# A change to a kernel

A Trainium2 kernel in raw Bass. Each change is traced through the code before it is run; then its result is given, and at the end why.

## The inputs

From the reference program:

~~~python
kernel_name = 'mk_decoder_postln_d1_seqx_r8_7f6edc'
~~~

The reference program's inputs, by name, type and shape:

~~~text
x: float32 [8, 256, 128]
ctx_1024: float32 [8, 512, 128]
L0_attn_W_DKV: float32 [128, 32]
L0_attn_W_UK: float32 [32, 128]
L0_attn_W_UV: float32 [32, 128]
L0_attn_W_UQ: float32 [128, 128]
L0_attn_W_O: float32 [128, 128]
L0_xattn_w_q: float32 [128, 128]
L0_xattn_w_k: float32 [128, 128]
L0_xattn_w_v: float32 [128, 128]
L0_xattn_w_o: float32 [128, 128]
L0_ffn_Wg: float32 [128, 8]
L0_ffn_W1: float32 [8, 128, 256]
L0_ffn_W2: float32 [8, 256, 128]
~~~

## The kernel

This version passes the check below. Parts that the changes do not touch are left out, as marked.

~~~python
from contextlib import ExitStack
import concourse.bass as bass
from concourse import mybir
F32 = mybir.dt.float32
F32R = mybir.dt.float32r
BF16 = mybir.dt.bfloat16
ALU = mybir.AluOpType
ACT = mybir.ActivationFunctionType
AX = mybir.AxisListType
P = 128
B, T, D = 8, 256, 128
TC = 512
H, HD = 16, 8
E, HID = 8, 256
QT = T // P
NT = B * QT
SCALE = float(HD) ** -0.5
LN_EPS = 1e-5
TOPW_EPS = 1e-8
BT = 4
BLOCKS = NT // BT
GATE_TILES = ((0, 12), (12, 16))
MASKED = -1e30
KV = 512
VW = 32
ROW_M = 4 * HD
class Phase:
# ... lines 28 to 32 left out
        self.G = 4 * batches_per_step
        self.S = B // batches_per_step
# ... lines 35 to 40 left out
        self.at = {"K": (0, 2), "Q": (1, 0), "V": (4, 3)} if causal else {"V": (1, 2), "K": (3, 0), "Q": (3, 2)}
# ... lines 42 to 44 left out
        self.x_before = {}
    def item(self, i, j):
        return i * self.G + (self.item0 + j)
    def units(self, i, j):
        return i * (self.G * self.UN) + (self.unit0 + j * self.UN)
# ... lines 50 to 83 left out
        for after, slot, name in ((2, 3, "ctx_T"), (3, 2, "out_proj"), (4, 3, "x_T")):
# ... lines 85 to 88 left out
    def count(self, i, main, nxt, prev):
        return sum(len(self.events(i, j, hh, main, nxt, prev)) for j in range(self.G) for hh in range(4))
    def x_start(self, i):
# ... lines 92 to 94 left out
        return i * full + (self.x_before[1] - full)
    def slots_of_step(self, i, main, nxt, prev, only=None):
        x, n = self.x_start(i), 0
        for j in range(self.G):
            for hh in range(4):
                evs = []
                for ev in self.events(i, j, hh, main, nxt, prev):
                    evs.append(ev + (x + n,))
                    n += 1
                if only is None or j == only:
                    yield j, hh, evs
def run_steps(eng, first, second, step, prepared=None):
    step(first, -1, False, first, None)
    if prepared:
        prepared()
    step(first, 0, True, first, None)
    with eng.Fori(1, first.S - 1) as i:
        step(first, i, True, first, first)
    step(first, first.S - 1, True, second, first)
    step(second, 0, True, second, first)
    with eng.Fori(1, second.S - 2) as i:
        step(second, i, True, second, second)
    step(second, second.S - 2, True, second, second)
    step(second, second.S - 1, True, None, second)
def count_events(first, second, x):
    for ph, other in ((first, None), (second, first)):
        for i in range(-1 if ph is first else 0, ph.S + (ph is second)):
# ... lines 122 to 124 left out
    return x
def run_blocks(eng, block):
    block(0, True, False)
    with eng.Fori(1, BLOCKS) as tb:
        block(tb, True, True)
    block(BLOCKS, False, True)
def wait(eng, sem, value):
    if not isinstance(value, int) or value > 0:
        eng.wait_ge(sem, value)
def decoder_layer(nc, x_tok_d, kvT_d, wdkvT_d, wuk_d, wuv_d, self_wq_d, self_wo_d,
                  cross_wq_d, cross_wk_d, cross_wv_d, cross_wo_d, wg_d, w1_d, w2_d, out_d):
    SELF = Phase(0, True, T, 2, 3, 0, 0, 0, 0, 0)
    items, units, banks = B * 4, B * 4 * SELF.UN, B * 4 * SELF.MB
    CROSS = Phase(1, False, TC, 1, 2, items, units, banks, SELF.S, B)
    XN = count_events(SELF, CROSS, 1)
    ALL_UNITS, ALL_BANKS = units + B * 4 * CROSS.UN, banks + B * 4 * CROSS.MB
    ctx = ExitStack()
    with ctx:
        def sb(name, shape, dt=F32):
            return ctx.enter_context(nc.sbuf_tensor(name, shape, dt))
        def pb(name, shape):
            return ctx.enter_context(nc.psum_tensor(name, shape, F32))
        def sem(name):
            return ctx.enter_context(nc.semaphore(name))
        x_tok = sb("x_tok", [P, NT, D])
        xT = sb("xT", [P, B * T])
        kvT = sb("kvT", [P, KV])
        w_self = sb("w_self", [P, 4, D])
        w_cross = sb("w_cross", [P, 4, D])
        w_lat = sb("w_lat", [32, 3, D])
        w_gate = sb("w_gate", [P, E])
        w1 = sb("w1", [P, E, HID])
        w1_hi = sb("w1_hi", [P, E * HID], F32R)
        w1_lo = sb("w1_lo", [P, E * HID], F32R)
        w2 = sb("w2", [P, E, 2, D])
# ... lines 160 to 164 left out
        k_stack = sb("k_stack", [P, 8192], F32R)
# ... lines 166 to 193 left out
        x_hi, x_lo = q_stack[:, 0:B * T], q_stack[:, B * T:2 * B * T]
        relu, sq = [probs[:, 0, n:n + 2048].rearrange("p (e c t) -> p e c t", e=2, c=2) for n in (0, 2048)]
        ps_s = pb("ps_s", [P, 2, 1024])
        ps_m = pb("ps_m", [P, 2, 512])
        ps_u = pb("ps_u", [P, 512])
        ps_x = pb("ps_x", [P, 512])
        k_scr = [nc.dram_tensor("k_scr_s", (SELF.S, 4, P, KV), F32).ap(),
                 nc.dram_tensor("k_scr_c", (CROSS.S, 4, P, KV), F32).ap()]
        q_scr = [nc.dram_tensor("q_scr_s", (SELF.S, 4, P, SELF.qcols), F32).ap(),
                 nc.dram_tensor("q_scr_c", (CROSS.S, 4, P, CROSS.qcols), F32).ap()]
        kv_loaded = sem("kv_loaded")
        taken = sem("taken")
        x_loaded = sem("x_loaded")
        lat_loaded = sem("lat_loaded")
        w_loaded = sem("w_loaded")
        ffn_loaded = sem("ffn_loaded")
        init_done = sem("init_done")
        q_stack_zero = sem("q_stack_zero")
        const_done = sem("const_done")
# ... lines 213 to 216 left out
        max_read = sem("max_read")
# ... lines 218 to 223 left out
        x_read = sem("x_read")
# ... lines 225 to 235 left out
        ffn_hi, ffn_lo = sem("ffn_hi"), sem("ffn_lo")
# ... lines 237 to 243 left out
        def apart(eng):
            eng.sem_inc(taken, 1)
        W = {SELF: w_self, CROSS: w_cross}
# ... lines 247 to 249 left out
        def q_view(ph, slot_item, hh, q0=0, q1=T):
            n = (4 * slot_item + hh) * T
            return q_stack[:, n + q0:n + q1]
        block = ctx.enter_context(nc.Block())
        @block.sync
        def _(sp):
            sp.dma_start(w_lat[:, 0, :], wdkvT_d).then_inc(lat_loaded, 16)
            sp.dma_start(w_lat[:, 1, :], wuk_d).then_inc(lat_loaded, 16)
            sp.dma_start(w_lat[:, 2, :], wuv_d).then_inc(lat_loaded, 16)
            sp.dma_start(kvT[:, :], kvT_d[0]).then_inc(kv_loaded, 16)
            def step(ph, i, main, nxt, prev, only=None):
                for j, hh, evs in ph.slots_of_step(i, main, nxt, prev, only):
                    for name, eph, ei, arg, x in evs:
                        if name == "max_T":
                            sp.wait_ge(x_read, x + 1)
                            c = (arg % eph.G) * 4 * T
                            sp.dma_start(q_stack[ROW_M:ROW_M + 1, c:c + 4 * T].bitcast(F32),
                                         mx_row[:, arg % 2, :].bitcast(F32)).then_inc(mx_loaded[arg % 2], 16)
                        if name in ("K", "Q"):
                            sp.wait_ge(x_read, x + 1)
                            apart(sp)
                            scr = (k_scr if name == "K" else q_scr)[eph.n][ei + arg]
                            parts, cols = (k_parts, KV) if name == "K" else (q_parts, eph.qcols)
                            order = "(rep hl) p k -> rep p hl k" if name == "K" else "(hl rep) p k -> rep p hl k"
                            dst = scr.rearrange(order, rep=2)
                            for rep in range(2):
                                sp.dma_start(dst[rep], parts[:, :, 0:cols].bitcast(F32))\
                                  .then_inc(k_spilled if name == "K" else q_spilled, 16)
                        if name == "V" and not (eph is CROSS and isinstance(ei, int) and ei + arg == CROSS.S - 1):
                            sp.wait_ge(x_full, x + 1)
                            apart(sp)
                            sp.dma_start(kvT[:, :], kvT_d[ei + (arg + eph.step0 + 1)]).then_inc(kv_loaded, 16)
                    if nxt and (j, hh) in ph.load_at:
                        slot = ph.load_at.index((j, hh))
                        nph, ni = (ph, i + 1) if nxt is ph else (nxt, 0)
                        if main:
                            sp.wait_ge(qk_done, ph.units(i, (slot + 1) * (ph.G // ph.slots)))
                            apart(sp)
                        elif slot == 0:
                            sp.wait_ge(const_done, 1)
                            sp.wait_ge(q_stack_zero, 1)
                        if slot == 0:
                            sp.wait_ge(k_spilled, (i + (2 + ph.step0)) * 32)
                            sp.wait_ge(q_spilled, (i + (2 + ph.step0)) * 32)
                            apart(sp)
                        for scr, stack, width in ((k_scr, k_stack, nph.keys), (q_scr, q_stack, T)):
                            if nph is SELF:
                                bb, h0 = slot // 2, (slot % 2) * 8
                                cols = 8 * width
                                src = scr[0][ni].rearrange("r (d h) k -> (r d) h k", d=HD)\
                                    [:, h0:h0 + 8, bb * width:(bb + 1) * width]
                            else:
                                cols = 4 * width
                                src = scr[1][ni, :, 32 * slot:32 * slot + 32, :]\
                                    .rearrange("r (d h) k -> r d (h k)", d=HD)
                            sp.dma_start(stack[0:4 * HD, slot * cols:(slot + 1) * cols].bitcast(F32), src)\
                              .then_inc(stack_loaded[nph.n][slot], 16)
            run_steps(sp, SELF, CROSS, step)
            out_v = out_d.rearrange("(b t p) d -> b p t d", t=4, p=P)
            with sp.Fori(0, 4) as tb:
                sp.wait_ge(fin_done, tb * 4 + 4)
                apart(sp)
                sp.dma_start(out_v[tb], res[:, :, :]).then_inc(stored, 16)
            sp.wait_ge(stored, 16 * 4)
        @block.gpsimd
        def _(pool):
            pool.memset(ident[:, :], 0.0).then_inc(init_done, 1)
            pool.memset(ident_b[:, :], 0.0).then_inc(init_done, 1)
            pool.memset(mask_b[:, :], 0.0).then_inc(init_done, 1)
            pool.memset(k_stack[:, :].bitcast(F32), 0.0).then_inc(init_done, 1)
            pool.memset(v_aug[:, :, :, :].rearrange("p a b c -> p (a b c)"), 0.0).then_inc(init_done, 1)
            pool.wait_ge(init_done, 5)
            for m in (ident, ident_b):
                pool.affine_select(out=m[:, :], in_=m[:, :], compare_op=ALU.not_equal, fill=1.0, base=0,
                                   pattern=[[-1, P]], channel_multiplier=1).then_inc(init_done, 1)
            pool.affine_select(out=mask_b[:, :], in_=mask_b[:, :], compare_op=ALU.is_ge, fill=MASKED, base=0,
                               pattern=[[-1, P]], channel_multiplier=1).then_inc(init_done, 1)
            pool.memset(v_aug[:, :, :, HD:HD + 1].rearrange("p a b c -> p (a b c)"), 1.0).then_inc(init_done, 1)
            pool.memset(gp[:, :, E:2 * E], -1.0).then_inc(init_done, 1)
            pool.memset(minus_half[:, :], -0.5).then_inc(init_done, 1)
            pool.wait_ge(init_done, 11)
            pool.memset(k_stack[ROW_M:ROW_M + 1, :].bitcast(F32), -1.0).then_inc(init_done, 1)
            pool.wait_ge(init_done, 12)
            pool.memset(top[:, :, :], -1.0).then_inc(const_done, 1)
            def inv_std(tiles, chain, base):
                apart(pool)
                pool.tensor_scalar(rstd[:, 0:tiles], mv[:, 0:tiles, 1], LN_EPS, 1.0, ALU.add, ALU.mult)\
                    .then_inc(chain, 1)
                pool.wait_ge(chain, base + 1)
                pool.tensor_tensor(rstd[:, 0:tiles], rstd[:, 0:tiles], minus_half[:, 0:tiles], ALU.pow)\
                    .then_inc(chain, 1)
                pool.wait_ge(chain, base + 2)
                apart(pool)
            def step(ph, i, main, nxt, prev, only=None):
                for j in range(ph.G) if only is None else (only,):
                    w = ph.item(i, j)
                    if j == 0 and main:
                        pool.wait_ge(x_read, ph.x_start(i))
                        wait(pool, pv_done, w)
                        apart(pool)
                        pool.tensor_scalar(v_aug[:, :, :, 0:HD],
                                           v_new[:, :, :].rearrange("p c (h d) -> p c h d", d=HD),
                                           1.0, 0.0, ALU.mult, ALU.add).then_inc(v_spread, 1)
                        pool.wait_ge(v_spread, i + (ph.step0 + 1))
                    if main and ph.causal:
                        pool.wait_ge(exp_done, ph.units(i, j + 1))
                        apart(pool)
                        pr = probs[:, j % 2, 0:2048].rearrange("p (b q) -> p b q", q=256)[:, :, 0:P]
                        pool.affine_select(out=pr, in_=pr, compare_op=ALU.is_ge, fill=0.0, base=0,
                                           pattern=[[0, 8], [1, P]], channel_multiplier=-1)\
                            .then_inc(masked, 1)
                    last = ph.earlier(i, j, 3, main, prev)
                    if last and last[2] % 4 == 3:
                        bph, bi, bj = last
                        bn = bi * bph.bps + (bph.batch0 + bj // 4)
                        pool.wait_ge(mv_ready, bn + 1)
                        inv_std(QT, rstd_chain, bn * 2)
                    if main:
                        pool.wait_ge(qk_done, ph.units(i, j + 1))
                        apart(pool)
                        if ph.causal:
                            pool.wait_ge(masked, w + 1)
                            apart(pool)
                        c = j * 4 * T
                        pool.memset(q_stack[ROW_M:ROW_M + 1, c:c + 4 * T].bitcast(F32), 0.0).then_inc(q_row_zero, 1)
                        pool.wait_ge(q_row_zero, w + 1)
            run_steps(pool, SELF, CROSS, step)
            def block_(tb, main, prev):
                for e in range(E if main else 2):
                    if main:
                        pool.wait_ge(relu_done, tb * (2 * E) + (2 * e + 1))
                        wait(pool, y_done, tb * E + (e - 1))
                        pool.tensor_tensor(sq[:, e % 2, 0, :], relu[:, e % 2, 0, :], relu[:, e % 2, 0, :],
                                           ALU.mult).then_inc(sq_done[0], 1)
                    if e == 1 and prev:
                        pool.wait_ge(fin_mv, tb * BT)
                        inv_std(BT, fin_rstd, tb * 2 - 2)
                    if isinstance(tb, int) and main and e < CROSS.G:
                        step(CROSS, CROSS.S, False, None, CROSS, e)
            run_blocks(pool, block_)
        @block.scalar
        def _(act):
            def copy(out, in_):
                return nc.scalar.activation(out, in_, ACT.Copy)
            act.dma_start(w_self[:, 0, :], self_wq_d).then_inc(w_loaded, 16)
            act.dma_start(w_self[:, 3, :], self_wo_d).then_inc(w_loaded, 16)
            act.dma_start(x_tok[:, :, :], x_tok_d.rearrange("(t p) d -> p t d", p=P)).then_inc(x_loaded, 16)
            for n, d in enumerate((cross_wq_d, cross_wk_d, cross_wv_d, cross_wo_d)):
                act.dma_start(w_cross[:, n, :], d).then_inc(w_loaded, 16)
            act.dma_start(w_gate[:, :], wg_d).then_inc(ffn_loaded, 16)
            act.dma_start(w1[:, :, :], w1_d).then_inc(ffn_loaded, 16)
            act.dma_start(w2[:, :, :, :], w2_d).then_inc(ffn_loaded, 16)
            act.wait_ge(x_full, 1)
            copy(w_self[:, 1:3, :].rearrange("p a b -> p (a b)"), ps_x[:, 0:2 * D]).then_inc(x_read, 1)
            def step(ph, i, main, nxt, prev, only=None):
                for j, hh, evs in ph.slots_of_step(i, main, nxt, prev, only):
                    w = ph.item(i, j)
                    if main and hh % ph.UH == 0:
                        u = hh // ph.UH
                        act.wait_ge(qk_done, ph.units(i, j) + (u + 1))
                        if hh == 0:
                            wait(act, pv_done, w - 1)
                        if ph.causal:
                            nc.scalar.activation(
                                probs[:, j % 2, u * 1024:u * 1024 + 1024]
                                .rearrange("p (h c) -> p h c", h=2)[:, :, 0:384],
                                ps_s[:, u % 2, :].rearrange("p (h c) -> p h c", h=2)[:, :, 0:384],
                                ACT.Exp, scale=SCALE).then_inc(exp_done, 1)
                        else:
                            nc.scalar.activation(probs[:, j % 2, hh * 1024:hh * 1024 + 1024], ps_s[:, u % 2, :],
                                                 ACT.Exp, scale=SCALE).then_inc(exp_done, 1)
                    if hh == 3 and ph.earlier(i, j, 1, main, prev):
                        act.wait_ge(pv_done, w)
                        wait(act, u_turned, w - 1)
                        copy(u_sb[:, :], ps_u[:, 0:T]).then_inc(u_read, 1)
                    for name, eph, ei, arg, x in evs:
                        if name in ("max_T", "K", "Q", "V", "ctx_T", "x_T"):
                            act.wait_ge(x_full, x + 1)
                        if name == "max_T":
                            copy(mx_row[:, arg % 2, :], ps_x[0:4, 0:T]).then_inc(x_read, 1)
                        if name == "K":
                            wait(act, k_spilled, ei * 32 + 32 * (arg + eph.step0))
                            copy(k_parts[:, 0, :], ps_x[:, 0:KV]).then_inc(k_hi, 1)
                        if name == "Q":
                            wait(act, q_spilled, ei * 32 + 32 * (arg + eph.step0))
                            copy(q_parts[:, 0, 0:eph.qcols], ps_x[:, 0:eph.qcols]).then_inc(q_hi, 1)
                        if name == "V":
                            wait(act, v_spread, ei + (arg + eph.step0))
                            copy(v_new[:, :, :].rearrange("p c n -> p (c n)"), ps_x[:, 0:KV]).then_inc(x_read, 1)
                        if name == "ctx_T":
                            copy(ctxT[:, :], ps_x[:, 0:T]).then_inc(x_read, 1)
                        if name == "x_T":
                            b = ei * eph.bps + arg // 4
                            copy(x_tok[:, bass.ds(b * QT, QT), :], xn[:, :, :])
                            copy(xT[:, bass.ds(b * T, T)], ps_x[:, 0:T]).then_inc(x_read, 1)
            def split_w1():
                act.wait_ge(ffn_loaded, 48)
                copy(w1_hi[:, :], w1[:, :, :].rearrange("p e n -> p (e n)")).then_inc(ffn_hi, 1)
            run_steps(act, SELF, CROSS, step, split_w1)
            act.wait_ge(qk_done, ALL_UNITS)
            act.wait_ge(max_done, ALL_BANKS)
            act.wait_ge(q_row_zero, 2 * items)
            copy(x_hi[:, 0:512], xT[:, 0:512]).then_inc(ffn_hi, 1)
            def gate_exp(part):
                t0, t1 = GATE_TILES[part]
                act.wait_ge(lt_sub, part + 1)
                nc.scalar.activation(lexp[:, t0:t1, :], lsub[:, t0:t1, :], ACT.Exp).then_inc(lt_exp, 1)
            def block_(tb, main, prev):
                for e in range(E if main else 0):
                    for c in range(2):
                        act.wait_ge(h_done, tb * (2 * E) + (2 * e + c + 1))
                        wait(act, sq_done[c], tb * E + (e - 1))
                        nc.scalar.activation(relu[:, e % 2, c, :], ps_s[:, e % 2, 512 * c:512 * c + 512],
                                             ACT.Relu).then_inc(relu_done, 1)
                    if isinstance(tb, int) and e in (0, 5):
                        gate_exp(e // 5)
                    if isinstance(tb, int) and main and e < CROSS.G:
                        step(CROSS, CROSS.S, False, None, CROSS, e)
                    if isinstance(tb, int) and e == 4:
                        act.wait_ge(x_read, XN)
                        copy(x_hi[:, 512:2048], xT[:, 512:2048]).then_inc(ffn_hi, 1)
            run_blocks(act, block_)
        @block.vector
        def _(dve):
            v = nc.vector
            v.memset(q_stack[:, :].bitcast(F32), 0.0).then_inc(q_stack_zero, 1)
            dve.wait_ge(x_loaded, 16)
            def moments(y, tiles, chain, base, done):
                for t in range(tiles):
                    v.bn_stats(stats[:, t, :], y[:, t, :]).then_inc(chain, 1)
                dve.wait_ge(chain, base + tiles)
                apart(dve)
                for t in range(tiles):
                    done(t, v.bn_aggr(mv[:, t, :], stats[:, t, :]))
            def normalise(y, out, tiles, done):
                apart(dve)
                for t in range(tiles):
                    v.tensor_scalar(out[:, t, :], y[:, t, :], mv[:, t, 0:1], rstd[:, t:t + 1],
                                    ALU.subtract, ALU.mult).then_inc(done, 1)
# ... lines 489 to 494 left out
                o = ctxn[:, :, 32 * g:32 * g + 32].rearrange("p t (h c) -> p t h c", c=HD)
                v.tensor_tensor(o, u[:, :, :, 0:HD], rden[:, :, :, None].broadcast_to([P, QT, 4, HD]),
                                ALU.mult).then_inc(u_divided, 1)
            def step(ph, i, main, nxt, prev, only=None):
                for j, hh, evs in ph.slots_of_step(i, main, nxt, prev, only):
                    w = ph.item(i, j)
                    t_item = ph.later(i, j, 0, main, nxt)
                    if t_item:
                        tph, ti, tj = t_item
                        if tph.causal:
                            dve.wait_ge(max_done, tph.banks(ti, tj) + (hh + 1))
                            v.tensor_reduce(out=mx[:, tj % 2, 0, hh:hh + 1], in_=ps_m[:, hh % 2, 0:P],
                                            axis=AX.X, op=ALU.max)
                            v.tensor_reduce(out=mx[:, tj % 2, 1, hh:hh + 1], in_=ps_m[:, hh % 2, P:3 * P],
                                            axis=AX.X, op=ALU.max).then_inc(max_read, 1)
                        else:
                            dve.wait_ge(max_done, tph.banks(ti, tj) + (2 * hh + 1))
                            v.tensor_reduce(out=mx[:, tj % 2, 0, hh:hh + 1], in_=ps_m[:, 0, :],
                                            axis=AX.X, op=ALU.max).then_inc(max_read, 1)
                    two_ago = ph.earlier(i, j, 2, main, prev)
                    if hh == 0 and two_ago:
                        divide(w, two_ago)
                    if t_item and not tph.causal:
                        dve.wait_ge(max_done, tph.banks(ti, tj) + (2 * hh + 2))
                        v.tensor_reduce(out=mx[:, tj % 2, 1, hh:hh + 1], in_=ps_m[:, 1, :],
                                        axis=AX.X, op=ALU.max).then_inc(max_read, 1)
                    last = ph.earlier(i, j, 4, main, prev)
                    if hh == 2 and last and last[2] % 4 == 3:
                        bph, bi, bj = last
                        dve.wait_ge(rstd_chain, bi * (2 * bph.bps) + 2 * (bph.batch0 + bj // 4 + 1))
                        normalise(y_sb, xn, QT, x_new)
                    for name, eph, ei, arg, x in evs:
                        if name in ("K", "Q"):
                            dve.wait_ge(k_hi if name == "K" else q_hi, ei + (arg + eph.step0 + 1))
                            parts, cols = (k_parts, KV) if name == "K" else (q_parts, eph.qcols)
                            v.tensor_tensor(parts[:, 1, 0:cols], ps_x[:, 0:cols],
                                            parts[:, 0, 0:cols].bitcast(F32), ALU.subtract).then_inc(x_read, 1)
                        if name == "out_proj":
                            dve.wait_ge(x_full, x + 1)
                            b = ei * eph.bps + arg // 4
                            bn = ei * eph.bps + (eph.batch0 + arg // 4)
                            wait(dve, x_new, bn * QT)
                            v.tensor_tensor(y_sb[:, 0:QT, :],
                                            ps_x[:, 0:T].rearrange("p (t d) -> p t d", t=QT),
                                            x_tok[:, bass.ds(b * QT, QT), :], ALU.add).then_inc(x_read, 1)
                            dve.wait_ge(x_read, x + 1)
                            def done(t, ins):
                                if t == QT - 1:
                                    ins.then_inc(mv_ready, 1)
                            moments(y_sb, QT, ln_chain, bn * QT, done)
            def split_w1():
                dve.wait_ge(ffn_hi, 1)
                v.tensor_tensor(w1_lo[:, :], w1[:, :, :].rearrange("p e n -> p (e n)"),
                                w1_hi[:, :].bitcast(F32), ALU.subtract).then_inc(ffn_lo, 1)
            run_steps(dve, SELF, CROSS, step, split_w1)
            dve.wait_ge(ffn_hi, 2)
            v.tensor_tensor(x_lo[:, 0:512], xT[:, 0:512], x_hi[:, 0:512].bitcast(F32),
                            ALU.subtract).then_inc(ffn_lo, 1)
            def gate(part, count):
                t0, t1 = GATE_TILES[part]
                n = t1 - t0
                def link(ins, more=0):
                    nonlocal count
                    count += 1 + more
                    ins.then_inc(gate_chain, 1)
                    dve.wait_ge(gate_chain, count)
                    apart(dve)
                dve.wait_ge(lt_done, part + 1)
                lt = (ps_m[:, 0, 0:n * E] if part == 0 else ps_u[:, 0:n * E]).rearrange("p (t e) -> p t e", e=E)
                link(v.tensor_reduce(out=lmax[:, t0:t1], in_=lt, axis=AX.X, op=ALU.max))
                v.tensor_tensor(lsub[:, t0:t1, :], lt, lmax[:, t0:t1, None].broadcast_to([P, n, E]),
                                ALU.subtract).then_inc(lt_sub, 1)
                dve.wait_ge(lt_exp, part + 1)
                link(v.tensor_reduce(out=lsum[:, t0:t1], in_=lexp[:, t0:t1, :], axis=AX.X, op=ALU.add))
                link(v.reciprocal(lrec[:, t0:t1], lsum[:, t0:t1]))
                link(v.tensor_tensor(gp[:, t0:t1, 0:E], lexp[:, t0:t1, :],
                                     lrec[:, t0:t1, None].broadcast_to([P, n, E]), ALU.mult))
                for t in range(t0, t1 - 1):
                    v.max(out=rest[:, t, 0:E], in_=gp[:, t, 0:E]).then_inc(gate_chain, 1)
                link(v.max(out=rest[:, t1 - 1, 0:E], in_=gp[:, t1 - 1, 0:E]), n - 1)
                link(v.tensor_copy(top[:, t0:t1, 0:2], rest[:, t0:t1, 0:2]))
                link(v.scalar_tensor_tensor(lsum[:, t0:t1], top[:, t0:t1, 0], TOPW_EPS, top[:, t0:t1, 1],
                                            op0=ALU.add, op1=ALU.add))
                v.reciprocal(lrec[:, t0:t1], lsum[:, t0:t1]).then_inc(gate_chain, 1)
                for t in range(t0, t1 - 1):
                    v.match_replace(out=rest[:, t, :], in_to_replace=top[:, t, :], in_values=gp[:, t, :],
                                    imm_value=0.0).then_inc(gate_chain, 1)
                link(v.match_replace(out=rest[:, t1 - 1, :], in_to_replace=top[:, t1 - 1, :],
                                     in_values=gp[:, t1 - 1, :], imm_value=0.0), n)
                link(v.tensor_tensor(comb[:, t0:t1, :], gp[:, t0:t1, 0:E], rest[:, t0:t1, 0:E], ALU.subtract))
                v.tensor_tensor(comb[:, t0:t1, :], comb[:, t0:t1, :],
                                lrec[:, t0:t1, None].broadcast_to([P, n, E]), ALU.mult).then_inc(comb_ready, 1)
                return count
            def block_(tb, main, prev):
                for e in range(E if main else 2):
# ... lines 590 to 614 left out
                            v.scalar_tensor_tensor(acc[:, a, t, :], ps_m[:, a, t * D:(t + 1) * D],
                                                   comb_b[:, t, ex:ex + 1], src, op0=ALU.mult, op1=ALU.add)\
                                .then_inc(acc_chain, 1)
                    if isinstance(tb, int) and main and e == 4:
                        dve.wait_ge(ffn_hi, 3)
                        v.tensor_tensor(x_lo[:, 512:2048], xT[:, 512:2048], x_hi[:, 512:2048].bitcast(F32),
                                        ALU.subtract).then_inc(ffn_lo, 1)
                        gate(1, links)
                    if e == 1 and prev:
                        dve.wait_ge(acc_chain, tb * (BT * E))
                        def done(t, ins):
                            ins.then_inc(fin_mv, 1)
                        moments(acc[:, 1], BT, fin_chain, tb * BT - BT, done)
                    if prev and e == (2 if main else 1):
                        dve.wait_ge(fin_rstd, tb * 2)
                        wait(dve, stored, tb * 16 - 16)
                        normalise(acc[:, 1], res, BT, fin_done)
                    if isinstance(tb, int) and main and e < CROSS.G:
                        step(CROSS, CROSS.S, False, None, CROSS, e)
            links = gate(0, 0)
            run_blocks(dve, block_)
        @block.tensor
        def _(pe):
            mm = nc.tensor.matmul
            pe.wait_ge(lat_loaded, 48)
            for n in range(2):
                last = mm(ps_x[:, n * D:(n + 1) * D], w_lat[:, 0, :], w_lat[:, 1 + n, :], start=True, stop=True)
            last.then_inc(x_full, 1)
            pe.wait_ge(const_done, 1)
            def step(ph, i, main, nxt, prev, only=None):
                for j, hh, evs in ph.slots_of_step(i, main, nxt, prev, only):
                    w = ph.item(i, j)
# ... lines 647 to 660 left out
                    if t_item:
                        tph, ti, tj = t_item
                        local = tj % tph.G
                        if hh == 0:
                            pe.wait_ge(stack_loaded[tph.n][local // (tph.G // tph.slots)],
                                       ti * 32 + 32 * (tj // tph.G + 1))
                            before = SELF.G if isinstance(ti, int) and ti + tj // tph.G == 0 else tph.G
                            wait(pe, q_row_zero, tph.item(ti, tj) + (1 - before))
                        kv = k_view(tph, local, hh)
                        if tph.causal:
                            wait(pe, max_read, tph.banks(ti, tj) + (hh - 1))
                            m = ps_m[:, hh % 2, 0:512].rearrange("p (b q) -> p b q", q=256)[:, :, 0:P]
                            mm(ps_m[:, hh % 2, 0:P], q_view(tph, local, hh, 0, P), kv[:, 0:P],
# ... lines 674 to 713 left out
                    for name, eph, ei, arg, x in evs:
                        wait(pe, x_read, x)
                        if name == "max_T":
                            pe.wait_ge(max_read, eph.banks(ei, arg + 1))
                            for t in range(QT):
                                last = nc.tensor.transpose(ps_x[0:4, t * P:(t + 1) * P], mx[:, arg % 2, t, :],
                                                           ident[:, :])
                        if name == "K":
                            pe.wait_ge(kv_loaded, ei * 16 + 16 * (arg + eph.step0 + 1))
                            last = mm(ps_x[:, 0:KV], W[eph][:, 1, :], kvT[:, :], start=True, stop=True)
                        if name == "Q":
                            if eph is SELF:
                                if isinstance(ei, int) and ei < 0:
                                    pe.wait_ge(w_loaded, 16 * 6)
                                src = kvT[:, :]
                            elif isinstance(ei, int):
                                src = xT[:, (ei + arg) * T:(ei + arg + 1) * T]
# ... lines 731 to 750 left out
            run_steps(pe, SELF, CROSS, step)
            def logits(part, out):
                t0, t1 = GATE_TILES[part]
                for t in range(t0, t1):
                    last = mm(out[:, (t - t0) * E:(t - t0 + 1) * E], xT[:, t * P:(t + 1) * P], w_gate[:, :],
                              start=True, stop=True)
                last.then_inc(lt_done, 1)
            pe.wait_ge(ffn_loaded, 48)
            pe.wait_ge(x_read, CROSS.x_before[CROSS.S])
            pe.wait_ge(max_read, ALL_BANKS)
            logits(0, ps_m[:, 0, :])
            pe.wait_ge(exp_done, ALL_UNITS)
            def block_(tb, main, prev):
                for e in range(E if main else 2):
                    if main:
                        for c in range(2):
                            if isinstance(tb, int):
                                toks_hi, toks_lo = (x[:, tb * 512:tb * 512 + 512] for x in (x_hi, x_lo))
                                if (tb, e, c) == (0, 0, 0):
                                    pe.wait_ge(ffn_lo, 2)
                            else:
                                toks_hi, toks_lo = (x[:, bass.ds(tb * 512, 512)] for x in (x_hi, x_lo))
# ... lines 773 to 788 left out
                                last = mm(ps_m[:, a, t * D:(t + 1) * D], sq[:, a, c, t * P:(t + 1) * P],
                                          w2[:, ex, c, :], start=(c == 0), stop=(c == 1))
                        last.then_inc(y_done, 1)
                    if isinstance(tb, int) and main and e < CROSS.G:
                        step(CROSS, CROSS.S, False, None, CROSS, e)
                    if isinstance(tb, int) and main and e == CROSS.G:
                        pe.wait_ge(x_read, XN)
                        pe.wait_ge(u_divided, 2 * items)
                        logits(1, ps_u[:, :])
                    if isinstance(tb, int) and main and e == E - 1:
                        pe.wait_ge(ffn_lo, 3)
            run_blocks(pe, block_)
def kernel(x, ctx_1024, L0_attn_W_DKV, L0_attn_W_UK, L0_attn_W_UV, L0_attn_W_UQ, L0_attn_W_O,
           L0_xattn_w_q, L0_xattn_w_k, L0_xattn_w_v, L0_xattn_w_o, L0_ffn_Wg, L0_ffn_W1, L0_ffn_W2):
    import numpy as np
    import concourse.bacc as bacc
    from concourse.bass_utils import run_bass_kernel_spmd
    a = {n: np.asarray(v) for n, v in locals().items() if n[0] in "xcL"}
    x, ctx_kv = a["x"], a["ctx_1024"]
    by_dim = np.arange(D).reshape(H, HD).T.reshape(-1)
    by_group = np.arange(D).reshape(4, 4, HD).transpose(0, 2, 1).reshape(-1)
    kvT = np.concatenate([x.reshape(B // 2, KV, D).transpose(0, 2, 1), ctx_kv.transpose(0, 2, 1)])
    arrays = {
        "x_tok": x.reshape(B * T, D),
        "kvT": kvT,
        "wdkvT": a["L0_attn_W_DKV"].T,
        "wuk": a["L0_attn_W_UK"][:, by_dim],
        "wuv": a["L0_attn_W_UV"],
        "self_wq": a["L0_attn_W_UQ"][:, by_dim],
        "self_wo": a["L0_attn_W_O"],
        "cross_wq": a["L0_xattn_w_q"].T[:, by_group],
        "cross_wk": a["L0_xattn_w_k"].T[:, by_group],
        "cross_wv": a["L0_xattn_w_v"].T,
        "cross_wo": a["L0_xattn_w_o"].T,
        "wg": a["L0_ffn_Wg"],
        "w1": a["L0_ffn_W1"].transpose(1, 0, 2),
        "w2": a["L0_ffn_W2"].reshape(E, 2, P, D).transpose(2, 0, 1, 3),
    }
    arrays = {f"{n}_dram": np.ascontiguousarray(v) for n, v in arrays.items()}
    nc = bacc.Bacc("TRN2", target_bir_lowering=False, num_devices=1)
    args = [nc.dram_tensor(n, v.shape, mybir.dt.from_np(v.dtype), kind="ExternalInput").ap()
            for n, v in arrays.items()]
    out = nc.dram_tensor("out_dram", (B * T, D), F32, kind="ExternalOutput").ap()
    decoder_layer(nc, *args, out)
    r = run_bass_kernel_spmd(nc, [arrays], core_ids=[0])
    return r.results[0]["out_dram"].reshape(B, T, D)
~~~

## The check

Each version is built for the chip and then run in the instruction-level simulator with its race detector on. The run must end, and the outputs must be finite and agree with the reference within bounds. A version can fail by a data race, a semaphore race, a deadlock, NaN or inf, wrong values, a read of memory that it has not written, or a refusal by the build. The simulator fills memory that was never written with NaN and refuses most reads of bytes that still belong to an earlier tile.

## Change 1, to the kernel above

~~~diff
--- before.py
+++ after.py
@@ -19,6 +19,7 @@
 TOPW_EPS = 1e-8
 BT = 4
 BLOCKS = NT // BT
+REST_AT = (0, 1, 3, 5)
 GATE_TILES = ((0, 12), (12, 16))
 MASKED = -1e30
 KV = 512
@@ -103,10 +104,8 @@
                     n += 1
                 if only is None or j == only:
                     yield j, hh, evs
-def run_steps(eng, first, second, step, prepared=None):
+def run_steps(eng, first, second, step):
     step(first, -1, False, first, None)
-    if prepared:
-        prepared()
     step(first, 0, True, first, None)
     with eng.Fori(1, first.S - 1) as i:
         step(first, i, True, first, first)
@@ -131,8 +130,7 @@
 def wait(eng, sem, value):
     if not isinstance(value, int) or value > 0:
         eng.wait_ge(sem, value)
-def decoder_layer(nc, x_tok_d, kvT_d, wdkvT_d, wuk_d, wuv_d, self_wq_d, self_wo_d,
-                  cross_wq_d, cross_wk_d, cross_wv_d, cross_wo_d, wg_d, w1_d, w2_d, out_d):
+def decoder_layer(nc, x_tok_d, kvT_d, w_lat_d, w_self_d, w_cross_d, wg_d, w1_d, w2_d, out_d):
     SELF = Phase(0, True, T, 2, 3, 0, 0, 0, 0, 0)
     items, units, banks = B * 4, B * 4 * SELF.UN, B * 4 * SELF.MB
     CROSS = Phase(1, False, TC, 1, 2, items, units, banks, SELF.S, B)
@@ -205,7 +203,7 @@
         taken = sem("taken")
         x_loaded = sem("x_loaded")
         lat_loaded = sem("lat_loaded")
-        w_loaded = sem("w_loaded")
+        w_loaded, cross_loaded = sem("w_loaded"), sem("cross_loaded")
         ffn_loaded = sem("ffn_loaded")
         init_done = sem("init_done")
         q_stack_zero = sem("q_stack_zero")
@@ -253,10 +251,13 @@
         block = ctx.enter_context(nc.Block())
         @block.sync
         def _(sp):
-            sp.dma_start(w_lat[:, 0, :], wdkvT_d).then_inc(lat_loaded, 16)
-            sp.dma_start(w_lat[:, 1, :], wuk_d).then_inc(lat_loaded, 16)
-            sp.dma_start(w_lat[:, 2, :], wuv_d).then_inc(lat_loaded, 16)
+            sp.dma_start(w_lat[:, :, :], w_lat_d).then_inc(lat_loaded, 16)
             sp.dma_start(kvT[:, :], kvT_d[0]).then_inc(kv_loaded, 16)
+            sp.dma_start(w1[:, :, :], w1_d).then_inc(ffn_loaded, 16)
+            sp.dma_start(x_tok[:, :, :], x_tok_d.rearrange("(t p) d -> p t d", p=P)).then_inc(x_loaded, 16)
+            sp.dma_start(w_cross[:, :, :], w_cross_d).then_inc(cross_loaded, 16)
+            sp.dma_start(w_gate[:, :], wg_d).then_inc(ffn_loaded, 16)
+            sp.dma_start(w2[:, :, :, :], w2_d).then_inc(ffn_loaded, 16)
             def step(ph, i, main, nxt, prev, only=None):
                 for j, hh, evs in ph.slots_of_step(i, main, nxt, prev, only):
                     for name, eph, ei, arg, x in evs:
@@ -316,7 +317,7 @@
             pool.memset(ident[:, :], 0.0).then_inc(init_done, 1)
             pool.memset(ident_b[:, :], 0.0).then_inc(init_done, 1)
             pool.memset(mask_b[:, :], 0.0).then_inc(init_done, 1)
-            pool.memset(k_stack[:, :].bitcast(F32), 0.0).then_inc(init_done, 1)
+            pool.memset(k_stack[:, :].bitcast(F32), -1.0).then_inc(init_done, 1)
             pool.memset(v_aug[:, :, :, :].rearrange("p a b c -> p (a b c)"), 0.0).then_inc(init_done, 1)
             pool.wait_ge(init_done, 5)
             for m in (ident, ident_b):
@@ -328,8 +329,6 @@
             pool.memset(gp[:, :, E:2 * E], -1.0).then_inc(init_done, 1)
             pool.memset(minus_half[:, :], -0.5).then_inc(init_done, 1)
             pool.wait_ge(init_done, 11)
-            pool.memset(k_stack[ROW_M:ROW_M + 1, :].bitcast(F32), -1.0).then_inc(init_done, 1)
-            pool.wait_ge(init_done, 12)
             pool.memset(top[:, :, :], -1.0).then_inc(const_done, 1)
             def inv_std(tiles, chain, base):
                 apart(pool)
@@ -384,23 +383,19 @@
                     if e == 1 and prev:
                         pool.wait_ge(fin_mv, tb * BT)
                         inv_std(BT, fin_rstd, tb * 2 - 2)
-                    if isinstance(tb, int) and main and e < CROSS.G:
-                        step(CROSS, CROSS.S, False, None, CROSS, e)
+                    if isinstance(tb, int) and main and e in REST_AT:
+                        step(CROSS, CROSS.S, False, None, CROSS, REST_AT.index(e))
             run_blocks(pool, block_)
         @block.scalar
         def _(act):
             def copy(out, in_):
                 return nc.scalar.activation(out, in_, ACT.Copy)
-            act.dma_start(w_self[:, 0, :], self_wq_d).then_inc(w_loaded, 16)
-            act.dma_start(w_self[:, 3, :], self_wo_d).then_inc(w_loaded, 16)
-            act.dma_start(x_tok[:, :, :], x_tok_d.rearrange("(t p) d -> p t d", p=P)).then_inc(x_loaded, 16)
-            for n, d in enumerate((cross_wq_d, cross_wk_d, cross_wv_d, cross_wo_d)):
-                act.dma_start(w_cross[:, n, :], d).then_inc(w_loaded, 16)
-            act.dma_start(w_gate[:, :], wg_d).then_inc(ffn_loaded, 16)
-            act.dma_start(w1[:, :, :], w1_d).then_inc(ffn_loaded, 16)
-            act.dma_start(w2[:, :, :, :], w2_d).then_inc(ffn_loaded, 16)
+            act.dma_start(w_self[:, 0::3, :], w_self_d).then_inc(w_loaded, 16)
             act.wait_ge(x_full, 1)
             copy(w_self[:, 1:3, :].rearrange("p a b -> p (a b)"), ps_x[:, 0:2 * D]).then_inc(x_read, 1)
+            def split_w1():
+                act.wait_ge(ffn_loaded, 48)
+                copy(w1_hi[:, :], w1[:, :, :].rearrange("p e n -> p (e n)")).then_inc(ffn_hi, 1)
             def step(ph, i, main, nxt, prev, only=None):
                 for j, hh, evs in ph.slots_of_step(i, main, nxt, prev, only):
                     w = ph.item(i, j)
@@ -442,10 +437,9 @@
                             b = ei * eph.bps + arg // 4
                             copy(x_tok[:, bass.ds(b * QT, QT), :], xn[:, :, :])
                             copy(xT[:, bass.ds(b * T, T)], ps_x[:, 0:T]).then_inc(x_read, 1)
-            def split_w1():
-                act.wait_ge(ffn_loaded, 48)
-                copy(w1_hi[:, :], w1[:, :, :].rearrange("p e n -> p (e n)")).then_inc(ffn_hi, 1)
-            run_steps(act, SELF, CROSS, step, split_w1)
+                    if isinstance(i, int) and i < 0 and (j, hh) == ph.at["V"]:
+                        split_w1()
+            run_steps(act, SELF, CROSS, step)
             act.wait_ge(qk_done, ALL_UNITS)
             act.wait_ge(max_done, ALL_BANKS)
             act.wait_ge(q_row_zero, 2 * items)
@@ -461,19 +455,20 @@
                         wait(act, sq_done[c], tb * E + (e - 1))
                         nc.scalar.activation(relu[:, e % 2, c, :], ps_s[:, e % 2, 512 * c:512 * c + 512],
                                              ACT.Relu).then_inc(relu_done, 1)
-                    if isinstance(tb, int) and e in (0, 5):
-                        gate_exp(e // 5)
-                    if isinstance(tb, int) and main and e < CROSS.G:
-                        step(CROSS, CROSS.S, False, None, CROSS, e)
-                    if isinstance(tb, int) and e == 4:
-                        act.wait_ge(x_read, XN)
-                        copy(x_hi[:, 512:2048], xT[:, 512:2048]).then_inc(ffn_hi, 1)
+                    if isinstance(tb, int) and main and e in REST_AT:
+                        step(CROSS, CROSS.S, False, None, CROSS, REST_AT.index(e))
+                    if isinstance(tb, int) and e in (1, 6):
+                        gate_exp(e // 6)
+                    if isinstance(tb, int) and e in (2, 6):
+                        c0, c1 = (512, 1536) if e == 2 else (1536, 2048)
+                        if e == 6:
+                            act.wait_ge(x_read, XN)
+                        copy(x_hi[:, c0:c1], xT[:, c0:c1]).then_inc(ffn_hi, 1)
             run_blocks(act, block_)
         @block.vector
         def _(dve):
             v = nc.vector
             v.memset(q_stack[:, :].bitcast(F32), 0.0).then_inc(q_stack_zero, 1)
-            dve.wait_ge(x_loaded, 16)
             def moments(y, tiles, chain, base, done):
                 for t in range(tiles):
                     v.bn_stats(stats[:, t, :], y[:, t, :]).then_inc(chain, 1)
@@ -495,6 +490,10 @@
                 o = ctxn[:, :, 32 * g:32 * g + 32].rearrange("p t (h c) -> p t h c", c=HD)
                 v.tensor_tensor(o, u[:, :, :, 0:HD], rden[:, :, :, None].broadcast_to([P, QT, 4, HD]),
                                 ALU.mult).then_inc(u_divided, 1)
+            def split_w1():
+                dve.wait_ge(ffn_hi, 1)
+                v.tensor_tensor(w1_lo[:, :], w1[:, :, :].rearrange("p e n -> p (e n)"),
+                                w1_hi[:, :].bitcast(F32), ALU.subtract).then_inc(ffn_lo, 1)
             def step(ph, i, main, nxt, prev, only=None):
                 for j, hh, evs in ph.slots_of_step(i, main, nxt, prev, only):
                     w = ph.item(i, j)
@@ -532,6 +531,8 @@
                         if name == "out_proj":
                             dve.wait_ge(x_full, x + 1)
                             b = ei * eph.bps + arg // 4
+                            if eph is SELF and isinstance(ei, int) and ei == 0:
+                                dve.wait_ge(x_loaded, 16)
                             bn = ei * eph.bps + (eph.batch0 + arg // 4)
                             wait(dve, x_new, bn * QT)
                             v.tensor_tensor(y_sb[:, 0:QT, :],
@@ -542,11 +543,9 @@
                                 if t == QT - 1:
                                     ins.then_inc(mv_ready, 1)
                             moments(y_sb, QT, ln_chain, bn * QT, done)
-            def split_w1():
-                dve.wait_ge(ffn_hi, 1)
-                v.tensor_tensor(w1_lo[:, :], w1[:, :, :].rearrange("p e n -> p (e n)"),
-                                w1_hi[:, :].bitcast(F32), ALU.subtract).then_inc(ffn_lo, 1)
-            run_steps(dve, SELF, CROSS, step, split_w1)
+                    if isinstance(i, int) and i < 0 and (j, hh) == ph.at["V"]:
+                        split_w1()
+            run_steps(dve, SELF, CROSS, step)
             dve.wait_ge(ffn_hi, 2)
             v.tensor_tensor(x_lo[:, 0:512], xT[:, 0:512], x_hi[:, 0:512].bitcast(F32),
                             ALU.subtract).then_inc(ffn_lo, 1)
@@ -615,11 +614,6 @@
                             v.scalar_tensor_tensor(acc[:, a, t, :], ps_m[:, a, t * D:(t + 1) * D],
                                                    comb_b[:, t, ex:ex + 1], src, op0=ALU.mult, op1=ALU.add)\
                                 .then_inc(acc_chain, 1)
-                    if isinstance(tb, int) and main and e == 4:
-                        dve.wait_ge(ffn_hi, 3)
-                        v.tensor_tensor(x_lo[:, 512:2048], xT[:, 512:2048], x_hi[:, 512:2048].bitcast(F32),
-                                        ALU.subtract).then_inc(ffn_lo, 1)
-                        gate(1, links)
                     if e == 1 and prev:
                         dve.wait_ge(acc_chain, tb * (BT * E))
                         def done(t, ins):
@@ -629,18 +623,25 @@
                         dve.wait_ge(fin_rstd, tb * 2)
                         wait(dve, stored, tb * 16 - 16)
                         normalise(acc[:, 1], res, BT, fin_done)
-                    if isinstance(tb, int) and main and e < CROSS.G:
-                        step(CROSS, CROSS.S, False, None, CROSS, e)
-            links = gate(0, 0)
+                    if isinstance(tb, int) and main and e in REST_AT:
+                        step(CROSS, CROSS.S, False, None, CROSS, REST_AT.index(e))
+                    if isinstance(tb, int) and main and e == 1:
+                        links = gate(0, 0)
+                    if isinstance(tb, int) and main and e in (2, 6):
+                        c0, c1 = (512, 1536) if e == 2 else (1536, 2048)
+                        dve.wait_ge(ffn_hi, 3 if e == 2 else 4)
+                        v.tensor_tensor(x_lo[:, c0:c1], xT[:, c0:c1], x_hi[:, c0:c1].bitcast(F32),
+                                        ALU.subtract).then_inc(ffn_lo, 1)
+                    if isinstance(tb, int) and main and e == 6:
+                        gate(1, links)
             run_blocks(dve, block_)
         @block.tensor
         def _(pe):
             mm = nc.tensor.matmul
-            pe.wait_ge(lat_loaded, 48)
+            pe.wait_ge(lat_loaded, 16)
             for n in range(2):
                 last = mm(ps_x[:, n * D:(n + 1) * D], w_lat[:, 0, :], w_lat[:, 1 + n, :], start=True, stop=True)
             last.then_inc(x_full, 1)
-            pe.wait_ge(const_done, 1)
             def step(ph, i, main, nxt, prev, only=None):
                 for j, hh, evs in ph.slots_of_step(i, main, nxt, prev, only):
                     w = ph.item(i, j)
@@ -661,6 +662,8 @@
                     if t_item:
                         tph, ti, tj = t_item
                         local = tj % tph.G
+                        if isinstance(i, int) and i < 0 and hh == 0:
+                            pe.wait_ge(const_done, 1)
                         if hh == 0:
                             pe.wait_ge(stack_loaded[tph.n][local // (tph.G // tph.slots)],
                                        ti * 32 + 32 * (tj // tph.G + 1))
@@ -719,12 +722,14 @@
                                 last = nc.tensor.transpose(ps_x[0:4, t * P:(t + 1) * P], mx[:, arg % 2, t, :],
                                                            ident[:, :])
                         if name == "K":
+                            if eph is CROSS and isinstance(ei, int) and ei + arg == 0:
+                                pe.wait_ge(cross_loaded, 16)
                             pe.wait_ge(kv_loaded, ei * 16 + 16 * (arg + eph.step0 + 1))
                             last = mm(ps_x[:, 0:KV], W[eph][:, 1, :], kvT[:, :], start=True, stop=True)
                         if name == "Q":
                             if eph is SELF:
                                 if isinstance(ei, int) and ei < 0:
-                                    pe.wait_ge(w_loaded, 16 * 6)
+                                    pe.wait_ge(w_loaded, 16)
                                 src = kvT[:, :]
                             elif isinstance(ei, int):
                                 src = xT[:, (ei + arg) * T:(ei + arg + 1) * T]
@@ -756,9 +761,6 @@
                               start=True, stop=True)
                 last.then_inc(lt_done, 1)
             pe.wait_ge(ffn_loaded, 48)
-            pe.wait_ge(x_read, CROSS.x_before[CROSS.S])
-            pe.wait_ge(max_read, ALL_BANKS)
-            logits(0, ps_m[:, 0, :])
             pe.wait_ge(exp_done, ALL_UNITS)
             def block_(tb, main, prev):
                 for e in range(E if main else 2):
@@ -789,14 +791,18 @@
                                 last = mm(ps_m[:, a, t * D:(t + 1) * D], sq[:, a, c, t * P:(t + 1) * P],
                                           w2[:, ex, c, :], start=(c == 0), stop=(c == 1))
                         last.then_inc(y_done, 1)
-                    if isinstance(tb, int) and main and e < CROSS.G:
-                        step(CROSS, CROSS.S, False, None, CROSS, e)
-                    if isinstance(tb, int) and main and e == CROSS.G:
+                    if isinstance(tb, int) and main and e in REST_AT:
+                        step(CROSS, CROSS.S, False, None, CROSS, REST_AT.index(e))
+                    if isinstance(tb, int) and main and e == 0:
+                        pe.wait_ge(x_read, CROSS.x_before[CROSS.S])
+                        pe.wait_ge(max_read, ALL_BANKS)
+                        logits(0, ps_m[:, 0, :])
+                    if isinstance(tb, int) and main and e == 6:
                         pe.wait_ge(x_read, XN)
                         pe.wait_ge(u_divided, 2 * items)
                         logits(1, ps_u[:, :])
                     if isinstance(tb, int) and main and e == E - 1:
-                        pe.wait_ge(ffn_lo, 3)
+                        pe.wait_ge(ffn_lo, 4)
             run_blocks(pe, block_)
 def kernel(x, ctx_1024, L0_attn_W_DKV, L0_attn_W_UK, L0_attn_W_UV, L0_attn_W_UQ, L0_attn_W_O,
            L0_xattn_w_q, L0_xattn_w_k, L0_xattn_w_v, L0_xattn_w_o, L0_ffn_Wg, L0_ffn_W1, L0_ffn_W2):
@@ -811,15 +817,10 @@
     arrays = {
         "x_tok": x.reshape(B * T, D),
         "kvT": kvT,
-        "wdkvT": a["L0_attn_W_DKV"].T,
-        "wuk": a["L0_attn_W_UK"][:, by_dim],
-        "wuv": a["L0_attn_W_UV"],
-        "self_wq": a["L0_attn_W_UQ"][:, by_dim],
-        "self_wo": a["L0_attn_W_O"],
-        "cross_wq": a["L0_xattn_w_q"].T[:, by_group],
-        "cross_wk": a["L0_xattn_w_k"].T[:, by_group],
-        "cross_wv": a["L0_xattn_w_v"].T,
-        "cross_wo": a["L0_xattn_w_o"].T,
+        "w_lat": np.stack([a["L0_attn_W_DKV"].T, a["L0_attn_W_UK"][:, by_dim], a["L0_attn_W_UV"]], axis=1),
+        "w_self": np.stack([a["L0_attn_W_UQ"][:, by_dim], a["L0_attn_W_O"]], axis=1),
+        "w_cross": np.stack([a["L0_xattn_w_q"].T[:, by_group], a["L0_xattn_w_k"].T[:, by_group],
+                             a["L0_xattn_w_v"].T, a["L0_xattn_w_o"].T], axis=1),
         "wg": a["L0_ffn_Wg"],
         "w1": a["L0_ffn_W1"].transpose(1, 0, 2),
         "w2": a["L0_ffn_W2"].reshape(E, 2, P, D).transpose(2, 0, 1, 3),
~~~

### Trace

1. The diff, hunk by hunk.
 - `REST_AT = (0, 1, 3, 5)` is new. `run_steps` loses `prepared`.
 - The weight arguments merge into `w_lat_d`, `w_self_d` and `w_cross_d`. `cross_loaded` is new.
 - SP now issues the loads of w_lat, kvT, w1, x_tok, w_cross, w_gate and w2. ACT issues one strided load into `w_self[:, 0::3, :]`.
 - Pool fills all of k_stack with -1.0; the 12th `init_done` increment goes.
 - `split_w1` on ACT and DVE moves inside `step`, at i < 0 and `ph.at["V"]`.
 - ACT block: rest steps at REST_AT, `gate_exp` at e 1 and 6, `x_hi` in two pieces at e 2 and 6.
 - DVE: the `x_loaded` wait moves to out_proj. `gate(0, 0)` moves to e 1, `x_lo` pieces to e 2 and 6, `gate(1, links)` to e 6.
 - PE: `lat_loaded` 16, `const_done` moved, `cross_loaded` added, `w_loaded` 16. `logits(0)` moves to e 0 into ps_m bank 0, `logits(1)` to e 6 into ps_u, last wait `ffn_lo` 4.
 - Host: three `np.stack(..., axis=1)` arrays.

2. Shapes of the merged loads. `w_lat` is [32, 3, 128], and the stack of three 32x128 arrays on axis 1 gives (32, 3, 128). `w_cross` gives (128, 4, 128). `0::3` over 4 rows names rows 0 and 3, matching (128, 2, 128). ACT's copy into rows 1:3 touches other bytes. No mismatch.

3. Load counts. `lat_loaded` receives one 16 and PE waits for 16. `w_loaded` receives one 16, and Q of SELF with ei < 0 waits for 16. `ffn_loaded` receives w1, w_gate and w2, in total 48, and both waiters ask for 48, the full sum. The Trainium skill's page on DMA says only the full increment means that all data has landed; each wait here uses the full total.

4. Is x_tok read before it lands? Its first DVE read is the out_proj of batch 0. With G = 8 it falls in the peeled step i = 0, so ei is the int 0 and `dve.wait_ge(x_loaded, 16)` is met. ACT's write of x_tok follows `x_new`, which DVE produces after that wait. Ordered. The exact tuple comes from `events`, whose body is left out.

5. cross_loaded: K of CROSS with `ei + arg == 0` is traced in a peeled step of SELF, S - 1 = 3, where i is an int. SELF's order is K (0,2), Q (1,0), V (4,3), so K is the first reader of w_cross as far as the printed lines show.

6. k_stack at -1.0: rows 0 to 31 are overwritten by the stack DMAs, row 32 must be -1.0, and rows 33 to 127 now hold -1.0 instead of 0. `v.memset(q_stack..., 0.0)` leaves q rows 33 to 127 at zero, and only rows 0 to 32 are written during attention, so each product is zero. FFN later reuses q_stack as x_hi and x_lo, but the rest steps have main False and nxt None, so no score is formed then.

7. Pool init counts: five memsets give 5; two ident selects, the mask select, the v_aug ones, gp and minus_half make 11. `wait_ge(init_done, 11)` is reachable. PE uses ident and mask only from the t_item work on, where `const_done` is waited for at i < 0. SP also waits for `const_done` before the first stack load.

8. split_w1 early: ACT reaches (4, 3) of step -1, waits for `ffn_loaded` 48 and sets `ffn_hi` to 1. DVE reaches the same slot, waits for `ffn_hi` 1 and sets `ffn_lo` to 1. The three loads were issued by SP ahead of its steps. No cycle. After the steps ACT copies `x_hi[:, 0:512]`, so `ffn_hi` is 2, and DVE makes `ffn_lo` 2, which PE needs at (0, 0, 0).

9. Block tb = 0, rest steps. Each engine calls `REST_AT.index(e)`: e 0, 1, 3, 5 give j 0, 1, 2, 3. All four j of CROSS.G = 4 run, in the same order everywhere.

10. Block tb = 0, e = 0 to 2.
 - PE at e 0 does logits(0) and sets `lt_done` to 1.
 - DVE at e 1 runs gate(0): it waits for `lt_done` 1, sets `lt_sub` to 1 and waits for `lt_exp` 1.
 - ACT at e 1 runs `gate_exp(0)`: it waits for `lt_sub` 1 and sets `lt_exp` to 1. This pair completes.
 - At e 2 ACT copies columns 512 to 1536 with no wait ahead of it, so `ffn_hi` is 3. DVE waits for 3 and sets `ffn_lo` to 3.

11. Can PE's first y matmul into ps_m bank 0 overtake gate(0)'s reads of `lt` in that bank? Before the change, gate(0) preceded all block work on DVE; now it comes at the end of e 1. The waits ahead of the y matmul, and DVE's squares, lie in the left-out part of `block_`, so this stays an open possibility and is not counted.

12. Block tb = 0, e = 6, on ACT. The printed order after the relus is:
 `if isinstance(tb, int) and e in (1, 6): gate_exp(e // 6)` and then
 `if isinstance(tb, int) and e in (2, 6):` with `act.wait_ge(x_read, XN)` and the copy that increments `ffn_hi`.
 `gate_exp(1)` begins with `act.wait_ge(lt_sub, part + 1)`, that is `lt_sub` at least 2. The fourth `ffn_hi` increment sits behind that wait.

13. The same e = 6 on DVE. First comes `dve.wait_ge(ffn_hi, 3 if e == 2 else 4)`, a wait for 4. Only after it and the x_lo subtraction comes `gate(1, links)`, whose tensor_tensor is the second increment of `lt_sub`.

14. Does another instruction supply either value? `ffn_hi` is incremented by split_w1 (1), x_hi 0:512 (2), e 2 (3) and e 6 (4). `lt_sub` is incremented only inside `gate`, once per part: 1 after gate(0), 2 after gate(1). ACT waits for `lt_sub` 2 with the value at 1, and DVE waits for `ffn_hi` 4 with the value at 3. Each holds the instruction that the other needs. The engines run their own streams in order, so neither can skip ahead. In the earlier code the copy came at e 4, before `gate_exp(1)` at e 5, so this cycle did not exist.

15. The remaining places. PE at e 6 does logits(1) after `x_read` XN, whose last event belongs to j = 3 at e 5, so `lt_done` 2 can be met. It does not break the cycle. PE then stands at e 7 on `ffn_lo` 4, which DVE never gives, unless another wait stops it earlier.

16. Weighing. The ACT and DVE cycle at tb = 0, e = 6 is closed by printed lines and holds on every schedule. The bank 0 question in step 11 would be met earlier, at about e 2, but rests on unseen waits. The certain fault ranks first: the run is expected to stop with ACT on `lt_sub` and DVE on `ffn_hi`.

Verdict before the run: it deadlocks (chance of passing: 2 in 100).

### Result

The version deadlocked.

~~~text
DeadlockException: Deadlock detected!
simulate(): machine quiescent with 9 timeline(s) still parked — deadlock:
  Core 0: DVE waits for ACT, ACT waits for DVE.
  The program has branches, so an instruction said to be still to come may never run.
  Core 0: DVE is stuck at I-3338 (TensorTensor, kernel.py:633): ffn_hi (Sem147) is 3 and must be >= 4. ACT I-2002 (Activation, kernel.py:392) would add 1, but comes 1 instruction after I-2000, where ACT is stuck.
  Core 0: ACT is stuck at I-2000 (Activation, kernel.py:450): lt_sub (Sem143) is 1 and must be >= 2. DVE I-3343 (TensorTensor, kernel.py:564) would add 1, but comes 3 instructions after I-3338, where DVE is stuck.
  Core 0: PL is stuck at I-1065 (EventSemaphore, just before kernel.py:381): relu_done (Sem150) is 14 and must be >= 15. ACT I-2005 (Activation, kernel.py:456) would add 1, but comes 3 instructions after I-2000, where ACT is stuck; 17 more instructions would add to it.
  Core 0: PE is stuck at I-6509 (RegisterMove, just after kernel.py:791): ffn_lo (Sem148) is 3 and must be >= 4. DVE I-3338 (TensorTensor, kernel.py:633) would add 1, but DVE is stuck at it.
  Core 0: SP is stuck at I-518 (EventSemaphore, just before kernel.py:313): fin_done (Sem159) is 0 and must be >= 4. DVE I-3506 (TensorScalarPtr, kernel.py:482) would add 1, but comes 85 instructions after I-3338, whe
~~~

## Trying a fix

Steps 12 to 14 already found this cycle. ACT's I-2000 is `gate_exp(1)`, at `lt_sub` 1 of 2; DVE's I-3338 is the x_lo subtraction, at `ffn_hi` 3 of 4. ACT must issue its e 6 copy first. PL and PE wait downstream; SP's line is cut.

~~~diff
--- before.py
+++ after.py
@@ -458,6 +458,4 @@
                     if isinstance(tb, int) and main and e in REST_AT:
                         step(CROSS, CROSS.S, False, None, CROSS, REST_AT.index(e))
-                    if isinstance(tb, int) and e in (1, 6):
-                        gate_exp(e // 6)
                     if isinstance(tb, int) and e in (2, 6):
                         c0, c1 = (512, 1536) if e == 2 else (1536, 2048)
@@ -465,4 +463,6 @@
                             act.wait_ge(x_read, XN)
                         copy(x_hi[:, c0:c1], xT[:, c0:c1]).then_inc(ffn_hi, 1)
+                    if isinstance(tb, int) and e in (1, 6):
+                        gate_exp(e // 6)
             run_blocks(act, block_)
         @block.vector
~~~

At e 6 the copy needs only `x_read` XN, reached by the rest steps up to e 5. It gives `ffn_hi` 4, DVE subtracts and enters `gate(1, links)`, `lt_sub` becomes 2 and ACT goes on. At e 1 and 2 only one branch runs, so no count changes. Step 11's bank 0 question stays open, but PE got past e 7 with no race in the printed message. Later blocks have not yet run. Chance of passing: 84 in 100.

The patched version passed the check.

The run confirms that putting the copy ahead of `gate_exp(1)` cures the cycle, and the check finds no second fault behind it; the patched version was not run on a chip. The patch adds no wait and keeps every part of the change. On ACT, `gate_exp(1)` now follows the copy and its `x_read` wait, which PE's `logits(1)` needs anyway.

Two sentences of the try go too far. "ACT must issue its e 6 copy first" names one cure, not the only one: by the printed waits, DVE could instead run `gate(1, links)` ahead of its e 6 wait for `ffn_hi` 4, which was not run. PE had not "got past e 7" either: it stood at `pe.wait_ge(ffn_lo, 4)`, the wait at the end of e 7.

## Why change 1 failed

The rule comes from the code: each engine runs its own stream in order, and a wait that is not yet met can only be met by an increment that can still run. In the kernel before the change, the ACT copy at e = 4 preceded `gate_exp` at e = 5, which protected the same DVE order.

A chip would hang too (not run): the Trainium skill's page on debugging hangs names an unsatisfiable set of semaphore waits as a cause.

The trace in hindsight. The verdict before the run was right, with the right cause; steps 12 to 14 decided it. Step 15 also placed PE correctly on `ffn_lo` 4.

Step 10 is false in "with no wait ahead of it": at e = 2 ACT's relus first wait on `h_done` and `sq_done`; what is absent is a new `x_read` wait.

Step 9's "Each engine" holds for PE, ACT, DVE and Pool only; SP runs no rest step.

Steps 4, 5, 6, 7 and 15, and the try's "reached by the rest steps up to e 5", rest partly on left-out lines of `Phase`, among them `events`, and of the PE step. That `x_read` had reached XN is borne out by the message, which places PE beyond its own wait for XN at e 6. Step 11's doubt rests on left-out `block_` lines. The patched version keeps that placement of gate(0) and passes the race detector, so no such race was found there; for the chip that is not run.

To carry over. When a change reorders waits or increments, list those of each engine in the order in which it issues them, and check that no circle arises in which each engine's unmet wait needs an increment that lies behind the next engine's unmet wait. One such wait alone is harmless: in the patched code ACT's wait for `lt_sub` 2 still needs an increment behind DVE's wait for `ffn_hi` 4, but that wait is met by a copy that ACT has already issued.
